# Limiting how many indirect row scatters the GpSimd queue keeps in flight, in the GNN phase and in both expert passes

A Trainium2 kernel in raw Bass, reviewed for correctness before it was run.

## The reference

~~~python
import numpy as np
import jax
import jax.numpy as jnp
def _softmax(x, axis=-1):
    return jax.nn.softmax(x, axis=axis)
def _gelu(x):
    return jax.nn.gelu(x, approximate=True)
def _silu(x):
    return jax.nn.silu(x)
def _sigmoid(x):
    return jax.nn.sigmoid(x)
def _layernorm(x, axis=-1, eps=1e-05):
    m = jnp.mean(x, axis=axis, keepdims=True)
    v = jnp.var(x, axis=axis, keepdims=True)
    return (x - m) / jnp.sqrt(v + eps)
def _scatter_add(tgt, idx, src, axis=0):
    return tgt.at[idx].add(src)
def _segment_sum(src, seg, n):
    return jax.ops.segment_sum(src, seg, n)
kernel_name = 'mk_adj_ffn_d1_adj_r2_20ecc3'
def setup_inputs(seed: int=0):
    np.random.seed(seed)
    _w = jnp.asarray
    def _rec_inputs():
        import jax
        import jax.numpy as jnp
        _gk = jax.random.key(seed)
        x = -0.0005207 + 1.001 * jax.random.normal(jax.random.fold_in(_gk, 1), (128, 128, 128), jnp.float32)
        _w = (1.0 + jnp.arange(128, dtype=jnp.float32)) ** (-0.5)
        _w = _w / _w.mean()
        _pij = jnp.clip(0.03125 * _w[:, None] * _w[None, :], 0.0, 1.0)
        _a = jax.random.uniform(jax.random.fold_in(_gk, 2), (128, 128, 128)) < _pij
        _a = jnp.logical_or(_a, jnp.swapaxes(_a, -1, -2))
        _a = jnp.logical_or(_a, jnp.eye(128, dtype=bool))
        _af = _a.astype(jnp.float32)
        _af = _af * jax.random.uniform(jax.random.fold_in(_gk, 3), (128, 128, 128), jnp.float32, 0.05, 1)
        adj = _af
        return (x, adj)
    x, adj = _rec_inputs()
    def _L0_gnn_setup():
        import jax, jax.numpy as jnp
        import numpy as np
        EPS = 1e-07
        key = jax.random.key(seed)
        k1, k2, k3, k4, k5 = jax.random.split(key, 5)
        B, L, D, U = (8, 512, 128, 128)
        seq_data = jax.random.normal(k1, (B, L, D), dtype=jnp.float32)
        graph = jax.random.uniform(k2, (B, L, L), dtype=jnp.float32)
        scale = 1.0 / np.sqrt(D)
        e_weight = jax.random.normal(k3, (D, U), dtype=jnp.float32) * scale
        Wx = jax.random.normal(k4, (U, U), dtype=jnp.float32) * scale
        Wh = jax.random.normal(k5, (U, U), dtype=jnp.float32) * scale
        b = jnp.zeros((U,), dtype=jnp.float32)
        return {'seq_data': seq_data, 'graph': graph, 'e_weight': e_weight, 'Wx': Wx, 'Wh': Wh, 'b': b}
    _L0_gnn_all = _L0_gnn_setup()
    _L0_gnn_in = {k: v for k, v in _L0_gnn_all.items() if k in ('e_weight', 'Wx', 'Wh', 'b')}
    del _L0_gnn_all
    def _L0_ffn_setup():
        import jax, jax.numpy as jnp
        import numpy as np
        B, S, H, F, E, K = (8, 2048, 128, 256, 16, 2)
        EPS = 1e-05
        key = jax.random.key(seed)
        ks = jax.random.split(key, 9)
        sc = 0.02
        return {'x': jax.random.normal(ks[0], (B, S, H), dtype=jnp.float32), 'gate_w': jax.random.normal(ks[1], (H, E), dtype=jnp.float32) * sc, 'gate_b': jnp.zeros((E,), dtype=jnp.float32), 'w1': jax.random.normal(ks[2], (E, H, F), dtype=jnp.float32) * sc, 'b1': jnp.zeros((E, F), dtype=jnp.float32), 'w2': jax.random.normal(ks[3], (E, F, H), dtype=jnp.float32) * sc, 'b2': jnp.zeros((E, H), dtype=jnp.float32), 'gamma': jnp.ones((H,), dtype=jnp.float32), 'beta': jnp.zeros((H,), dtype=jnp.float32)}
    _L0_ffn_all = _L0_ffn_setup()
    _L0_ffn_in = {k: v for k, v in _L0_ffn_all.items() if k in ('gate_w', 'gate_b', 'w1', 'b1', 'w2', 'b2', 'gamma', 'beta')}
    del _L0_ffn_all
    return {'x': x, 'adj': adj, 'L0_gnn_e_weight': _L0_gnn_in['e_weight'], 'L0_gnn_Wx': _L0_gnn_in['Wx'], 'L0_gnn_Wh': _L0_gnn_in['Wh'], 'L0_gnn_b': _L0_gnn_in['b'], 'L0_ffn_gate_w': _L0_ffn_in['gate_w'], 'L0_ffn_gate_b': _L0_ffn_in['gate_b'], 'L0_ffn_w1': _L0_ffn_in['w1'], 'L0_ffn_b1': _L0_ffn_in['b1'], 'L0_ffn_w2': _L0_ffn_in['w2'], 'L0_ffn_b2': _L0_ffn_in['b2'], 'L0_ffn_gamma': _L0_ffn_in['gamma'], 'L0_ffn_beta': _L0_ffn_in['beta']}
def reference(x, adj, L0_gnn_e_weight, L0_gnn_Wx, L0_gnn_Wh, L0_gnn_b, L0_ffn_gate_w, L0_ffn_gate_b, L0_ffn_w1, L0_ffn_b1, L0_ffn_w2, L0_ffn_b2, L0_ffn_gamma, L0_ffn_beta):
    import jax
    import jax.numpy as jnp
    def _L0_gnn_ref(seq_data, graph, e_weight, Wx, Wh, b):
        import jax, jax.numpy as jnp
        import numpy as np
        EPS = 1e-07
        beta = jnp.einsum('bld,du->blu', seq_data, e_weight)
        norm = jnp.maximum(jnp.sum(graph, axis=2), EPS)
        beta = beta / norm[:, :, None]
        agg = jnp.einsum('blu,blm->bmu', beta, graph)
        B, L, U = agg.shape
        h0 = jnp.zeros((B, U), dtype=agg.dtype)
        def step(h, x):
            h = jnp.tanh(x @ Wx + h @ Wh + b)
            return (h, h)
        _, ys = jax.lax.scan(step, h0, jnp.swapaxes(agg, 0, 1))
        return jnp.swapaxes(ys, 0, 1)
    def _L0_ffn_ref(x, gate_w, gate_b, w1, b1, w2, b2, gamma, beta):
        import jax, jax.numpy as jnp
        import numpy as np
        B, S, H, F, E, K = (8, 2048, 128, 256, 16, 2)
        EPS = 1e-05
        gate_logits = x @ gate_w + gate_b
        topk_vals, topk_idx = jax.lax.top_k(gate_logits, K)
        topk_w = jax.nn.softmax(topk_vals, axis=-1)
        h = jax.nn.relu(jnp.einsum('bsh,ehf->bsef', x, w1) + b1)
        expert_out = jnp.einsum('bsef,efh->bseh', h, w2) + b2
        sel = jnp.take_along_axis(expert_out, topk_idx[:, :, :, None], axis=2)
        moe = jnp.sum(topk_w[..., None] * sel, axis=2)
        y = x + moe
        mu = jnp.mean(y, axis=-1, keepdims=True)
        var = jnp.var(y, axis=-1, keepdims=True)
        return (y - mu) / jnp.sqrt(var + EPS) * gamma + beta
    x = x + _L0_gnn_ref(_layernorm(x, axis=-1), adj, L0_gnn_e_weight, L0_gnn_Wx, L0_gnn_Wh, L0_gnn_b)
    x = x + _L0_ffn_ref(_layernorm(x, axis=-1), L0_ffn_gate_w, L0_ffn_gate_b, L0_ffn_w1, L0_ffn_b1, L0_ffn_w2, L0_ffn_b2, L0_ffn_gamma, L0_ffn_beta)
    return x
_drawn_inputs = setup_inputs
def setup_inputs(seed=0):
    import zlib
    import numpy as np
    out = dict(_drawn_inputs(seed))
    spreads = {'L0_gnn_b': (0.0, 0.1),
     'L0_ffn_gate_b': (0.0, 0.1),
     'L0_ffn_b1': (0.0, 0.8),
     'L0_ffn_b2': (0.0, 0.267),
     'L0_ffn_gamma': (1.0, 0.2),
     'L0_ffn_beta': (0.0, 0.1)}
    factors = {'L0_ffn_w1': 3.836, 'L0_ffn_w2': 3.031}
    for name, (base, spread) in spreads.items():
        noise = np.random.default_rng([zlib.crc32(name.encode()), seed]).standard_normal(out[name].shape)
        drawn = base * np.exp(spread * noise) if base else spread * noise
        out[name] = jnp.asarray(drawn.astype(out[name].dtype))
    for name, factor in factors.items():
        out[name] = (out[name] * factor).astype(out[name].dtype)
    return out
~~~

## The kernel before

This version passed the check below.

Parts that the change does not touch are left out, as marked.

~~~python
from contextlib import ExitStack
import concourse.bass as bass
from concourse import mybir
F32 = mybir.dt.float32
BF16 = mybir.dt.bfloat16
I32 = mybir.dt.int32
U32 = mybir.dt.uint32
ALU = mybir.AluOpType
ACT = mybir.ActivationFunctionType
AX_X = mybir.AxisListType.X
P = 128
QUAD = 4
NQ = P // QUAD
SLOTS = 8
UN = 4
GNN_EPS = 1e-7
LN_EPS = 1e-5
C_RSTD, C_NMR, C_W1, C_W2, C_TOKEN, C_POS1, C_POS2, C_SPARE = range(P, P + 8)
W_A = P + 8
C_Z, C_Y = P + 8, P + 8 + P
W_B = C_Y + P
NOWHERE = 1 << 20
def build(nc, x, adj, eW, Wx, Wh, b, gate_w, gate_b, w1, b1, w2, b2, gamma, beta, out):
    NE, _, F = w1.shape
    NBLK = P + NE
    NQUAD = NBLK // QUAD
    RING = 12
    NIT = NBLK + 8
    NIN = NBLK + 4
    PAIRS = NE // 2
    REGION = P * P + 2 * P
    TAIL = PAIRS * REGION
    SHIFT = 4096
    ROWS = TAIL + NE * P
    with ExitStack() as ctx:
        def sb(name, shape, dt=F32):
            return ctx.enter_context(nc.sbuf_tensor(name, shape, dt))
        front = ExitStack()
        def fsb(name, shape, dt=F32):
            return front.enter_context(nc.sbuf_tensor(name, shape, dt))
        def sem(name):
            return ctx.enter_context(nc.semaphore(name))
        bank = [ctx.enter_context(nc.psum_tensor(f"bank{i}", [P, 512], F32)) for i in range(8)]
# ... lines 44 to 98 left out
        AX = fsb("AX", [P, P, P])
        HT = fsb("HT", [P, 2, QUAD * P])
        x2r = fsb("x2r", [P, UN, QUAD * P])
        st = fsb("st", [P, SLOTS, QUAD, W_A])
        dd = fsb("dd", [P, 2, QUAD])
        ex = fsb("ex", [P, 2, QUAD])
        den = fsb("den", [P, QUAD])
        hot = fsb("hot", [P, 2, (QUAD + 1) * 2 * NE], BF16)
        picked = fsb("picked", [P, QUAD * 2, NE])
        x1T = fsb("x1T", [P, 2, QUAD * P])
        bnb = fsb("bnb", [P, SLOTS, QUAD, 6])
        mv = fsb("mv", [P, SLOTS, QUAD, 2])
        nrm = fsb("nrm", [P, SLOTS, QUAD])
        sc = fsb("sc", [P, 5, 2 * QUAD])
        scq = fsb("scq", [P, SLOTS, QUAD])
        bnb2 = fsb("bnb2", [P, 2, QUAD, 6])
        ve2 = fsb("ve2", [P, 2, QUAD])
        lgs = fsb("lgs", [P, 2, QUAD, NE])
        mvs = fsb("mvs", [P, 2, QUAD, 2])
        mx8 = fsb("mx8", [P, 2, QUAD, 8])
        ix8 = fsb("ix8", [P, 2, QUAD, 8], U32)
        s_ld = [sem(f"s_ld{i}") for i in range(SLOTS)]
        s_x2 = [sem(f"s_x2{i}") for i in range(UN)]
        s_w = sem("s_w")
        s_const = sem("s_const")
        s_scq = sem("s_scq")
        s_prep = sem("s_prep")
        s_prepe = sem("s_prepe")
        s_bn = sem("s_bn")
        s_st = sem("s_st")
        s_pc = sem("s_pc")
        s_xs = sem("s_xs")
        s_m1 = sem("s_m1")
        s_ae = sem("s_ae")
        s_rn = sem("s_rn")
        s_th = sem("s_th")
        s_ht = sem("s_ht")
        s_x1 = sem("s_x1")
        s_b2 = sem("s_b2")
        s_v2 = sem("s_v2")
        s_pr = sem("s_pr")
        s_r2 = sem("s_r2")
        s_keep = sem("s_keep")
        s_xt = sem("s_xt")
        s_xe = sem("s_xe")
        s_lg = sem("s_lg")
        s_l1 = sem("s_l1")
        s_l2 = sem("s_l2")
        s_mx = sem("s_mx")
        s_ix = sem("s_ix")
        s_kt = sem("s_kt")
        s_fill = sem("s_fill")
        s_fv = sem("s_fv")
        s_sct = [sem(f"s_sct{i}") for i in range(SLOTS)]
        s_dd, s_ex, s_w1, s_hot, s_nm, s_cnt, s_pos, s_sel, s_red, s_d, s_den, s_chain = (
            sem("s_" + k) for k in ("dd", "ex", "w1", "hot", "nm", "cnt", "pos", "sel", "red", "d", "den", "chain"))
        padded, starts, tables = sem("padded"), sem("starts"), sem("tables")
        padded_b, coded, s_row = sem("padded_b"), sem("coded"), sem("s_row")
        r_w, r_c, r_pool, r_b2, w2_ok = (sem(k) for k in ("r_w", "r_c", "r_pool", "r_b2", "w2_ok"))
        dram_a = nc.dram_tensor("rows_by_first", [ROWS, W_A], F32)
        dram_b = nc.dram_tensor("rows_by_second", [ROWS, W_B], F32)
        x_bt = x.rearrange("b l d -> l b d")
        a_bt = adj.rearrange("b l m -> l b m")
        block = front.enter_context(nc.Block())
        def hold(eng, semaphore, value):
            value = value if isinstance(value, int) else eng.to_reg(value)
            eng.wait_ge(s_const, 1)
            eng.wait_ge(semaphore, value)
        regs = {}
        def numbers(eng, table, most=NE - 1):
            n = regs[id(eng)] = regs.get(id(eng), 0) + 1
            four = [eng.alloc_register(f"expert{n}_{j}") for j in range(QUAD)]
            eng.reg_load(four, table)
            return [bass.RuntimeValue.of_register_unchecked(k).with_bounds(min_val=0, max_val=most) for k in four]
        def pad(eng, e0):
            for e in (e0, e0 + 4):
                for row in numbers(eng, padi[0:1, e:e + 4], ROWS - P):
                    eng.dma_start(dram_a.ap()[bass.ds(row, P), :], filler[:, 0:W_A]).then_inc(padded, 16)
        def pad_b(eng):
            for e in range(0, NE, 4):
                for row in numbers(eng, padi[0:1, NE + e:NE + e + 4], ROWS - P):
                    eng.dma_start(dram_b.ap()[bass.ds(row, P), :], filler[:, :]).then_inc(padded_b, 16)
        limit = {}
        def scatter(dst, idx, src, n):
            return nc.gpsimd.indirect_dma_start(dst, bass.IndirectOffsetOnAxis(ap=idx, axis=0), src, None,
                                                bounds_check=limit[n], oob_is_err=False)
        def beyond(q, n):
            return not (isinstance(q, int) and q < n)
        def quads(eng, body, n=UN):
            for u in range(n):
                body(u, u)
            with eng.Fori(1, NQ // n) as J:
                for u in range(n):
                    body(n * J + u, u)
        @block.sync
        def _(sp):
            for dst, src in ((eW_sb[:, :], eW), (Wx_sb[:, :], Wx), (Wh_sb[:, :], Wh),
                             (gw_sb[:, :], gate_w), (bcol[:, :], b.rearrange("(u o) -> u o", o=1)),
                             (gb_bc[:, :], gate_b.rearrange("(o e) -> o e", o=1).broadcast_to([P, NE]))):
                sp.dma_start(dst, src).then_inc(s_w, 16)
            def batches(q, u):
                if beyond(q, SLOTS):
                    sp.wait_ge(s_m1, q - SLOTS + 1)
                sp.dma_start(xq[:, u, :].rearrange("p (b d) -> p b d", b=QUAD),
                             x_bt[:, bass.ds(QUAD * q, QUAD), :]).then_inc(s_ld[u], 16)
                sp.dma_start(aq[:, u, :].rearrange("p (b d) -> p b d", b=QUAD),
                             a_bt[:, bass.ds(QUAD * q, QUAD), :]).then_inc(s_ld[u], 16)
            def tiles(q, u):
                if beyond(q, UN):
                    sp.wait_ge(s_x1, q - UN + 1)
                sp.dma_start(x2r[:, u, :].rearrange("p (i d) -> p i d", i=QUAD),
                             x[:, bass.ds(QUAD * q, QUAD), :]).then_inc(s_x2[u], 16)
            def filled(dst, w, n):
                return sp.dma_start(dst.rearrange("(i p) w -> p i w", p=P),
                                    filler[:, 0:w].rearrange("p (o w) -> p o w", o=1).broadcast_to([P, n, w]))
            quads(sp, batches, SLOTS)
            for u in range(UN):
                tiles(u, u)
            for k in range(3):
                sp.dma_start(b2k[k * NE:(k + 1) * NE, :], b2).then_inc(r_b2, 16)
            sp.dma_start(W2[:, :, :, :], w2.rearrange("e (c f) h -> f e c h", c=2)).then_inc(r_b2, 16)
            sp.wait_ge(s_fv, 1)
            filled(dram_a.ap()[TAIL:ROWS, :], W_A, NE).then_inc(s_fill, 16)
            for u in range(UN):
                tiles(UN + u, u)
            filled(dram_b.ap()[TAIL:ROWS, :], W_B, NE).then_inc(s_fill, 16)
            sp.dma_start(W1b[:, :, 0:F], w1.rearrange("e h f -> h e f")).then_inc(r_w, 16)
            for c in range(2):
                sp.dma_start(W1b[:, :, F + c], b1.rearrange("e (c f) -> c f e", c=2)[c],
                             allow_slow_non_contiguous=True).then_inc(r_w, 16)
            for dst, src in ((gm_bc, gamma), (bt_bc, beta)):
                sp.dma_start(dst[:, :], src.rearrange("(o e) -> o e", o=1).broadcast_to([P, P])).then_inc(r_w, 16)
            with sp.Fori(2, NQ // UN) as J:
                for u in range(UN):
                    tiles(UN * J + u, u)
            sp.wait_ge(starts, 1)
            pad(sp, 0)
        @block.gpsimd
        def _(pool):
            g = nc.gpsimd
            g.memset(ident[:, :], 0.0).then_inc(s_pc, 1)
            g.memset(mhalf[:, :], -0.5)
            g.memset(eps_ln[:, :], LN_EPS)
            pool.wait_ge(s_pc, 1)
            g.affine_select(out=ident[:, :], in_=ident[:, :], compare_op=ALU.not_equal, fill=1.0, base=0,
                            pattern=[[-1, P]], channel_multiplier=1).then_inc(s_pc, 1)
            pool.wait_ge(s_pc, 2)
            g.tensor_scalar(center[:, :], ident[:, :], -1.0 / P, None, ALU.add).then_inc(s_const, 1)
            g.memset(filler[:, :], 0.0).then_inc(s_pc, 1)
            pool.wait_ge(s_pc, 3)
            g.iota(filler[:, C_TOKEN:C_TOKEN + 1].bitcast(I32), [[0, 1]], base=NOWHERE, channel_multiplier=1)
            g.iota(filler[:, C_POS2:C_POS2 + 1].bitcast(I32), [[0, 1]], base=NOWHERE,
                   channel_multiplier=1).then_inc(s_fv, 1)
            g.memset(st[:, :, :, C_SPARE], 0.0).then_inc(s_row, 1)
            def scale(q, u):
                if u % 2 == 0:
                    return
                n = 3 * ((q + 1) // 2)
                pool.wait_ge(s_st, q + 1)
                g.tensor_tensor(sc[:, 1, :], mv[:, u - 1:u + 1, :, 1].rearrange("p u j -> p (u j)"), eps_ln[:, :], ALU.add)
                g.tensor_scalar(sc[:, 0, :], nrm[:, u - 1:u + 1, :].rearrange("p u j -> p (u j)"), GNN_EPS, None,
                                ALU.max).then_inc(s_pc, 1)
                pool.wait_ge(s_pc, n + 1)
                g.tensor_tensor(sc[:, 2, :], sc[:, 0, :], sc[:, 1, :], ALU.mult).then_inc(s_pc, 1)
                pool.wait_ge(s_pc, n + 2)
                g.tensor_tensor(sc[:, 3, :], sc[:, 0, :], sc[:, 2, :], ALU.mult).then_inc(s_pc, 1)
                pool.wait_ge(s_pc, n + 3)
                if beyond(q, SLOTS):
                    pool.wait_ge(s_xs, q - SLOTS + 1)
                g.tensor_tensor(scq[:, u - 1:u + 1, :].rearrange("p u j -> p (u j)"), sc[:, 3, :], mhalf[:, :],
                                ALU.pow).then_inc(s_scq, 2)
            def rstd(q, u):
                h = u % 2
                pool.wait_ge(s_v2, q + 1)
                g.tensor_tensor(st[:, u, :, C_RSTD], ve2[:, h, :], mhalf[:, 0:QUAD], ALU.pow).then_inc(s_r2, 1)
            def send(q, u):
                hold(pool, s_d, q + 1)
                for j in range(QUAD):
                    scatter(dram_a.ap(), st[:, u, j, C_POS1:C_POS1 + 1].bitcast(I32), st[:, u, j, :],
                            ROWS).then_inc(s_sct[u], 16)
            quads(pool, scale, SLOTS)
            pool.wait_ge(s_row, 1)
            for n in (P * P, ROWS):
                limit[n] = pool.to_reg(n - 1)
            g.memset(ones[:, :], 1.0).then_inc(r_pool, 1)
            g.memset(tri[:, :], 1.0).then_inc(r_pool, 1)
            g.memset(posr[:, :, :, :], 0.0).then_inc(r_pool, 1)
            pool.wait_ge(r_pool, 3)
            g.affine_select(out=tri[:, :], in_=tri[:, :], compare_op=ALU.is_gt, fill=0.0, base=0,
                            pattern=[[1, P]], channel_multiplier=-1)
            g.iota(iota_e[:, :], [[0, 2 * QUAD], [1, NE]], base=0, channel_multiplier=0,
                   allow_small_or_imprecise_dtypes=True)
            ends = posr[:, 1, QUAD, :].rearrange("p (r k o) -> p r k o", r=2, o=2)
            g.iota(ends[:, :, :, 0], [[0, 2], [REGION, PAIRS]], base=0, channel_multiplier=0,
                   allow_small_or_imprecise_dtypes=True)
            g.iota(ends[:, :, :, 1], [[0, 2], [-REGION, PAIRS]], base=1 - REGION, channel_multiplier=0,
                   allow_small_or_imprecise_dtypes=True).then_inc(r_pool, 1)
            g.iota(tok[:, :], [[1, P]], base=0, channel_multiplier=P).then_inc(r_pool, 1)
            pool.wait_ge(r_pool, 5)
            g.tensor_copy(base[:, :], posr[:, 1, QUAD, :]).then_inc(r_c, 1)
            def rest():
                g.iota(iota_b[:, :], [[P, 2]], base=0, channel_multiplier=1,
                       allow_small_or_imprecise_dtypes=True)
                g.memset(et_pe[:, :, :], 0)
                g.memset(et_act[:, :, :], 0)
                g.memset(sel[:, :, :], 0.0).then_inc(r_pool, 1)
                pool.wait_ge(r_pool, 6)
                for k in range(3):
                    g.affine_select(out=sel[:, :, :], in_=sel[:, :, :], compare_op=ALU.not_equal, fill=1.0,
                                    base=-NE * k, pattern=[[-1, NE], [0, P]],
                                    channel_multiplier=1).then_inc(r_pool, 1)
                    pool.wait_ge(r_pool, 7 + k)
            rest()
            def turn(q, u):
                if beyond(q, 1):
                    rstd(q - 1, (u - 1) % SLOTS)
                if beyond(q, 3):
                    send(q - 3, (u - 3) % SLOTS)
            quads(pool, turn, SLOTS)
            rstd(NQ - 1, SLOTS - 1)
            for k in range(3):
                send(NQ - 3 + k, SLOTS - 3 + k)
        @block.tensor
        def _(pe):
            mm = nc.tensor.matmul
            pe.wait_ge(s_w, 16 * 6)
            pe.wait_ge(s_const, 1)
            mm(bank[7][:, 0:P], eW_sb[:, :], center[:, :], start=True, stop=True).then_inc(s_prep, 1)
            pe.wait_ge(s_prepe, 1)
            mm(bank[7][:, P:2 * P], eWcT[:, :], Wx_sb[:, :], start=True, stop=True)
            mm(bank[7][:, 2 * P:2 * P + NE], center[:, :], gw_sb[:, :], start=True, stop=True).then_inc(s_prep, 1)
            pe.wait_ge(s_prepe, 2)
            def agg(q, u):
                pe.wait_ge(s_xs, q + 1)
                if beyond(q, 2):
                    pe.wait_ge(s_ae, q - 1)
                for j in range(QUAD):
                    i = mm(ps_agg[u % 2][:, j * P:(j + 1) * P], xs[:, u % 2, j * P:(j + 1) * P],
                           aq[:, u, j * P:(j + 1) * P], start=True, stop=True)
                i.then_inc(s_m1, 1)
            def turn_h(q, u):
                if beyond(q, 1):
                    pe.wait_ge(s_x1, q)
                for j in range(QUAD):
                    i = nc.tensor.transpose(ps_ht[:, j * P:(j + 1) * P], HT[:, u % 2, j * P:(j + 1) * P], ident[:, :])
                i.then_inc(s_ht, 1)
            def turn_x(q, u):
                pe.wait_ge(s_x1, q + 1)
                if beyond(q, 1):
                    pe.wait_ge(s_xe, q)
                for j in range(QUAD):
                    i = nc.tensor.transpose(ps_xt[:, j * P:(j + 1) * P], st[:, u % SLOTS, j, 0:P],
                                            ident[:, :])
                i.then_inc(s_xt, 1)
            def logits(q, u):
                pe.wait_ge(s_xe, q + 1)
                if beyond(q, 1):
                    pe.wait_ge(s_l1, q)
                for j in range(QUAD):
                    i = mm(ps_lg[:, j * NE:(j + 1) * NE], x1T[:, u % 2, j * P:(j + 1) * P], gwc[:, :],
                           start=True, stop=True)
# ... lines 360 to 375 left out
            def steps(q, u):
                for k in range(QUAD):
                    if k or beyond(q, 1):
                        pe.wait_ge(s_th, QUAD * q + k)
                        h = (u if k else u - 1) % 2
                        mm(ps_rnn[u % 2][:, k * P:(k + 1) * P], Wh_sb[:, :],
                           HT[:, h, ((k - 1) % QUAD) * P:((k - 1) % QUAD + 1) * P], start=False, stop=True,
                           skip_group_check=True).then_inc(s_rn, 1)
                    if k == 0 and not (isinstance(q, int) and q == NQ - 1):
                        fresh(q + 1, u + 1)
                    if k == 1 and beyond(q, 1):
                        turn_h(q - 1, u - 1)
                    if k == 2 and beyond(q, 3):
                        count(q - 3, u - 3)
                    if k == 2 and beyond(q, 2):
                        logits(q - 2, u - 2)
                    if k == 3 and beyond(q, 1):
                        turn_x(q - 1, u - 1)
            quads(pe, agg, SLOTS)
# ... lines 395 to 418 left out
        def _(act):
# ... lines 420 to 452 left out
            def steps(q, u):
                for k in range(QUAD):
                    if k == 0 and beyond(q, 2):
                        act.wait_ge(s_ht, q - 1)
                    act.wait_ge(s_rn, QUAD * q + k + 1)
                    a(HT[:, u % 2, k * P:(k + 1) * P], ps_rnn[u % 2][:, k * P:(k + 1) * P], ACT.Tanh,
                      bias=bcol[:, :]).then_inc(s_th, 1)
                    if k == 0 and beyond(q, 2):
                        x1T_out(q - 2, u - 2)
                    if k == 1 and beyond(q, 3):
                        exps(q - 3, u - 3)
            quads(act, first, SLOTS)
# ... lines 465 to 474 left out
        def _(dve):
# ... lines 476 to 488 left out
            def tile_a(q, u):
                dve.wait_ge(s_ht, q + 1)
                dve.wait_ge(s_x2[u % UN], 16 * (q - u % UN) // UN + 16)
                if beyond(q, SLOTS):
                    dve.wait_ge(s_sct[u], 64 * (q - u) // SLOTS)
                v.tensor_tensor(st[:, u, :, 0:P], ps_ht[:, :].rearrange("p (i d) -> p i d", i=QUAD),
                                x2r[:, u % UN, :].rearrange("p (i d) -> p i d", i=QUAD), ALU.add).then_inc(s_x1, 1)
# ... lines 496 to 500 left out
            def tile_b2(q, u):
                if beyond(q, 2):
                    hold(dve, s_nm, q - 1)
                hold(dve, s_b2, q + 1)
                for j in range(QUAD):
                    i = v.bn_aggr(mvs[:, u % 2, j, :], bnb2[:, u % 2, j, :])
# ... lines 507 to 526 left out
            def gate_3(q, u):
                h = u % 2
                if beyond(q, 2):
                    hold(dve, s_hot, q - 1)
                hold(dve, s_l2, q + 1)
                for j in range(QUAD):
                    i = v.max(mx8[:, h, j, :], lgs[:, h, j, :])
                i.then_inc(s_mx, 1)
            def gate_4(q, u):
                h = u % 2
                hold(dve, s_mx, q + 1)
                for j in range(QUAD):
                    i = v.max_index(ix8[:, h, j, :], mx8[:, h, j, :], lgs[:, h, j, :])
# ... lines 540 to 594 left out
            B = 3 * NE
# ... lines 596 to 621 left out
            def turn(q, u):
# ... lines 623 to 625 left out
                for part, lag in order:
                    if beyond(q, lag) and not (isinstance(q, int) and q - lag >= NQ):
                        part(q - lag, (u - lag) % SLOTS)
            quads(dve, turn, SLOTS)
# ... lines 630 to 658 left out
                            ALU.add).then_inc(coded, 1)
            dve.wait_ge(coded, 2)
            link(v.tensor_copy(vi[:, :, :], bank[7][0:1, :].rearrange("p (r i) -> p r i", r=2)[:, :, 0:NIN]))
            link(v.tensor_scalar(ei[:, :, :], vi[:, :, :], SHIFT.bit_length() - 1, None, ALU.arith_shift_right))
            v.tensor_scalar(si[:, :, :], vi[:, :, :], SHIFT - 1, None, ALU.bitwise_and)
            v.tensor_scalar(et_act[:, :, 0:NIN], ei[:, :, :], NE - 1, None, ALU.min)
            link(v.tensor_scalar(et_pe[:, :, 2:NIN + 2], ei[:, :, :], NE - 1, None, ALU.min))
            v.tensor_scalar(sti[:, :, :], si[:, :, :], float(P), None, ALU.mult).then_inc(tables, 1)
        front.close()
        R = sb("R", [P, RING, QUAD, W_B])
        xT = sb("xT", [P, 2, QUAD * P])
        wr = sb("wr", [P, 2, QUAD, F + 2])
        hs = sb("hs", [P, 2, 2, 2 * P])
        fsc = sb("fsc", [P, 2, QUAD])
        fst = sb("fst", [P, QUAD, 6])
        fmv = sb("fmv", [P, QUAD, 2])
        fve = sb("fve", [P, QUAD])
        fsd = sb("fsd", [P, QUAD])
        frs = sb("frs", [P, QUAD])
        e_beta = sem("e_beta")
        e_ld = [sem(f"e_ld{i}") for i in range(RING)]
        e_sc = [sem(f"e_sc{i}") for i in range(RING)]
        e_z, e_zt, e_xe, e_wc, e_h, e_r0, e_r1, e_o, e_acc, e_bn, e_ag, e_ve, e_sd, e_f1, e_f2, e_fin, e_rs = (
            sem("e_" + k) for k in ("z", "zt", "xe", "wc", "h", "r0", "r1", "o", "acc", "bn", "ag", "ve", "sd", "f1",
                                    "f2", "fin", "rs"))
        out_rows = out.rearrange("b l d -> (b l) d")
        ps_z, ps_h, ps_o = bank[0], (bank[1:3], bank[3:5]), bank[5:7]
        scrap = sb("scrap", [P, 1])
        def loads_of(r, G, u):
            return 64 * (G - u) // RING + 64
        with nc.Block() as block:
            def passes(eng, body):
                for r in range(2):
                    n = NQUAD // RING
                    for u in range(RING):
                        body(r, u, u + NQUAD * r, u, False)
                    with eng.Fori(1, n - 1) as J:
                        for u in range(RING):
                            body(r, RING * J + u, RING * J + u + NQUAD * r, u, False)
                    for u in range(RING):
                        q = NQUAD - RING + u
                        body(r, q, q + NQUAD * r, u, u == RING - 1)
            @block.sync
            def _(sp):
                def quad(r, q, G, u, last):
                    if not (isinstance(G, int) and G < RING):
                        sp.wait_ge(e_sc[u], 64 * (G - u) // RING)
                    rows = numbers(sp, sti[0:1, r, bass.ds(QUAD * q, QUAD)], ROWS - P)
                    for j, row in enumerate(rows):
                        if r == 0:
                            sp.dma_start(R[:, u, j, 0:W_A], dram_a.ap()[bass.ds(row, P), :]).then_inc(e_ld[u], 16)
                        else:
                            sp.dma_start(R[:, u, j, :], dram_b.ap()[bass.ds(row, P), :]).then_inc(e_ld[u], 16)
                sp.wait_ge(tables, 1)
                for u in range(SLOTS):
                    sp.wait_ge(s_sct[u], 64 * NQ // SLOTS)
                sp.wait_ge(s_fill, 32)
                sp.wait_ge(padded, 16 * NE)
                for r in range(2):
                    if r == 0:
                        for u in range(RING):
                            quad(r, u, u, u, False)
                        pad_b(sp)
                    else:
                        sp.wait_ge(padded_b, 16 * NE)
                        for u in range(RING):
                            sp.wait_ge(e_sc[u], 64 * NQUAD // RING)
                    with sp.Fori(1 - r, NQUAD // RING) as J:
                        for u in range(RING):
                            quad(r, RING * J + u, RING * J + u + NQUAD * r, u, False)
                for u in range(RING):
                    sp.wait_ge(e_sc[u], 64 * 2 * NQUAD // RING)
            @block.gpsimd
            def _(pool):
                g = nc.gpsimd
                def quad(r, q, G, u, last):
                    for j in range(QUAD):
                        if r == 0:
                            if j == 0:
                                hold(pool, e_beta, G + 1)
                            if j % 2 == 0:
                                hold(pool, e_acc, 2 * G + j // 2 + 1)
                            scatter(dram_b.ap(), R[:, u, j, C_POS2:C_POS2 + 1].bitcast(I32), R[:, u, j, :],
                                    ROWS).then_inc(e_sc[u], 16)
                        else:
                            if j == 0:
                                hold(pool, e_fin, G - NQUAD + 1)
                            scatter(out_rows, R[:, u, j, C_TOKEN:C_TOKEN + 1].bitcast(I32), R[:, u, j, C_Y:W_B],
                                    P * P).then_inc(e_sc[u], 16)
                passes(pool, quad)
            @block.tensor
            def _(pe):
                mm = nc.tensor.matmul
                pe.wait_ge(r_w, 16 * 5)
                pe.wait_ge(r_pool, 9)
                pe.wait_ge(w2_ok, 3 * NQ)
                pe.wait_ge(tables, 1)
                def turn(r, G, u):
                    if r:
                        pe.wait_ge(e_ld[u], loads_of(r, G, u))
                    else:
                        pe.wait_ge(e_z, G + 1)
                    if not (isinstance(G, int) and G < 1):
                        pe.wait_ge(e_xe, G)
                    for j in range(QUAD):
                        i = nc.tensor.transpose(ps_z[:, j * P:(j + 1) * P], R[:, u, j, C_Z:C_Y],
                                                ident[:, :])
                    i.then_inc(e_zt, 1)
                def first(G, u, h):
                    if h == 0:
                        pe.wait_ge(e_xe, G + 1)
                    pe.wait_ge(e_wc, 2 * G + h + 1)
                    for c in range(2):
                        for j in range(2 * h, 2 * h + 2):
                            i = mm(ps_h[c][h][:, (j % 2) * P:(j % 2 + 1) * P], wr[:, u % 2, j, c * P:(c + 1) * P],
                                   xT[:, u % 2, j * P:(j + 1) * P], start=True, stop=True)
                    i.then_inc(e_h, 1)
                def second(r, G, h, e):
                    n = 2 * G + h
                    if not (isinstance(G, int) and G < 1):
                        pe.wait_ge(e_acc, n - 1)
                    if not r:
                        pe.wait_ge(e_r0, n + 1)
                    pe.wait_ge(e_r1, n + 1)
                    for k in range(2):
                        o = ps_o[h][:, k * P:(k + 1) * P]
                        mm(o, sel[:, bass.ds(e[k], 1), :].rearrange("p o m -> p (o m)"), b2s[:, :], start=True,
                           stop=False, skip_group_check=True)
                        for c in range(2):
                            i = mm(o, hs[:, h, c, k * P:(k + 1) * P],
                                   W2[:, bass.ds(e[k], 1), c, :].rearrange("p o f -> p (o f)"), start=False,
                                   stop=c == 1, skip_group_check=True)
                    i.then_inc(e_o, 1)
                def experts(r, q):
                    return numbers(pe, et_pe[0:1, r, bass.ds(QUAD * q, QUAD)])
                def quad(r, q, G, u, last):
                    start = isinstance(q, int) and q == 0
                    if start:
                        turn(r, G, u)
                    first(G, u, 0)
                    e = experts(r, q)
                    if not start:
                        second(r, G - 1, 1, e[0:2])
                    first(G, u, 1)
                    if not last:
                        turn(r, G + 1, (u + 1) % RING)
                    second(r, G, 0, e[2:4])
                    if last:
                        second(r, G, 1, experts(r, q + 1))
                passes(pe, quad)
            @block.scalar
            def _(act):
                a = nc.scalar.activation
                act.wait_ge(tables, 1)
                act.wait_ge(r_w, 16 * 5)
                def turn_out(G, u):
                    act.wait_ge(e_zt, G + 1)
                    nc.scalar.copy(xT[:, u % 2, :], ps_z[:, :]).then_inc(e_xe, 1)
                def weights(r, q, G, u, j, e):
                    if j == 0 and not (isinstance(G, int) and G < 2):
                        act.wait_ge(e_h, 2 * G - 2)
                        if r == 0 or (isinstance(q, int) and q < 2):
                            act.wait_ge(e_r0, 2 * G - 2)
                        act.wait_ge(e_r1, 2 * G - 2)
                    i = nc.scalar.copy(wr[:, u % 2, j, :], W1b[:, bass.ds(e, 1), :].rearrange("p o f -> p (o f)"))
                    if j % 2:
                        i.then_inc(e_wc, 1)
                def relu(r, G, u, h):
                    n = 2 * G + h
                    act.wait_ge(e_h, n + 1)
                    if not (isinstance(G, int) and G < 1):
                        act.wait_ge(e_o, n - 1)
                    for c in range(2) if r else range(1, 2):
# ... lines 832 to 835 left out
                def root(G):
                    n = G - NQUAD
                    act.wait_ge(e_ve, n + 1)
                    if not (isinstance(n, int) and n < 1):
                        act.wait_ge(e_rs, n)
                    a(fsd[:, :], fve[:, :], ACT.Sqrt).then_inc(e_sd, 1)
                def experts(r, q):
                    return numbers(act, et_act[0:1, r, bass.ds(QUAD * q, QUAD)])
                def quad(r, q, G, u, last):
                    start = isinstance(q, int) and q == 0
                    if start:
                        for j, e in enumerate(experts(r, q)):
                            weights(r, q, G, u, j, e)
                        turn_out(G, u)
                    e = None if last else experts(r, q + 1)
                    v = (u + 1) % RING
                    relu(r, G, u, 0)
                    if not last:
                        weights(r, q + 1, G + 1, v, 0, e[0])
                        weights(r, q + 1, G + 1, v, 1, e[1])
                    relu(r, G, u, 1)
                    if not last:
                        turn_out(G + 1, v)
                        weights(r, q + 1, G + 1, v, 2, e[2])
                        weights(r, q + 1, G + 1, v, 3, e[3])
                    if r == 1 and not start:
                        root(G - 1)
                    if last and r == 1:
                        root(G)
                passes(act, quad)
            @block.vector
            def _(dve):
# ... lines 868 to 876 left out
                def relu(G, u, h):
                    n = 2 * G + h
                    dve.wait_ge(e_h, n + 1)
                    if not (isinstance(G, int) and G < 1):
                        dve.wait_ge(e_o, n - 1)
                    for k in range(2):
# ... lines 883 to 896 left out
                def norm_a(G, u):
                    m = G - NQUAD
                    hold(dve, e_acc, 2 * G + 2)
                    for j in range(QUAD):
                        i = v.bn_stats(fst[:, j, :], R[:, u, j, C_Y:W_B])
                    i.then_inc(e_bn, 1)
                    hold(dve, e_bn, m + 1)
                    v.memset(scrap[:, :], 0.0)
                    for j in range(QUAD):
# ... lines 906 to 928 left out
                def quad(r, q, G, u, last):
                    start = isinstance(q, int) and q == 0
                    before = (u - 1) % RING
                    if start and r == 0:
                        zed(r, G, u)
                    if not last and r == 0:
                        zed(r, G + 1, (u + 1) % RING)
                    if not r:
                        relu(G, u, 0)
                    if not start:
                        share(r, G - 1, before, 1)
                        if r:
                            norm_a(G - 1, before)
                    if not r:
                        relu(G, u, 1)
                        add_beta(G, u)
                    share(r, G, u, 0)
                    if r and not start:
                        norm_b(G - 1, before)
                    if last:
# ... lines 949 to 953 left out
_INS = ['x', 'adj', 'L0_gnn_e_weight', 'L0_gnn_Wx', 'L0_gnn_Wh', 'L0_gnn_b', 'L0_ffn_gate_w', 'L0_ffn_gate_b',
        'L0_ffn_w1', 'L0_ffn_b1', 'L0_ffn_w2', 'L0_ffn_b2', 'L0_ffn_gamma', 'L0_ffn_beta']
def kernel(**inputs):
# ... lines 957 to 962 left out
    for name in _INS:
        a = _np.ascontiguousarray(inputs[name])
        arrays[f"in_{name}_dram"] = a
        args.append(nc.dram_tensor(f"in_{name}_dram", a.shape, _mybir.dt.from_np(a.dtype), kind="ExternalInput").ap())
    args.append(nc.dram_tensor("out_0_dram", inputs['x'].shape, F32, kind="ExternalOutput").ap())
# ... lines 968 to 971 left out
~~~

## The change

The change caps the number of indirect scatters outstanding on the GpSimd queue at two. A helper, `few`, runs before each scatter and holds the queue until the scatter two places earlier has landed, reading the completion semaphores that already exist per slot (`s_sct`) and per ring entry (`e_sc`). The third and fourth scatters of a quad look at their own quad's semaphore, and the first two look at the previous quad's. Addresses, data and the other engines' waits stay as they were.

~~~diff
--- before.py
+++ after.py
@@ -181,8 +181,13 @@
         limit = {}
         def scatter(dst, idx, src, n):
             return nc.gpsimd.indirect_dma_start(dst, bass.IndirectOffsetOnAxis(ap=idx, axis=0), src, None,
                                                 bounds_check=limit[n], oob_is_err=False)
+        def few(n, u, j, slots, landed):
+            if j >= 2:
+                hold(nc.gpsimd, landed[u], 64 * (n - u) // slots + 16 * (j - 1))
+            elif not (isinstance(n, int) and n < 1):
+                hold(nc.gpsimd, landed[(u - 1) % slots], 64 * (n - 1 - (u - 1) % slots) // slots + 16 * (j + 3))
         def beyond(q, n):
             return not (isinstance(q, int) and q < n)
         def quads(eng, body, n=UN):
             for u in range(n):
@@ -273,8 +278,9 @@
                 g.tensor_tensor(st[:, u, :, C_RSTD], ve2[:, h, :], mhalf[:, 0:QUAD], ALU.pow).then_inc(s_r2, 1)
             def send(q, u):
                 hold(pool, s_d, q + 1)
                 for j in range(QUAD):
+                    few(q, u, j, SLOTS, s_sct)
                     scatter(dram_a.ap(), st[:, u, j, C_POS1:C_POS1 + 1].bitcast(I32), st[:, u, j, :],
                             ROWS).then_inc(s_sct[u], 16)
             quads(pool, scale, SLOTS)
             pool.wait_ge(s_row, 1)
@@ -737,13 +743,15 @@
                             if j == 0:
                                 hold(pool, e_beta, G + 1)
                             if j % 2 == 0:
                                 hold(pool, e_acc, 2 * G + j // 2 + 1)
+                            few(G, u, j, RING, e_sc)
                             scatter(dram_b.ap(), R[:, u, j, C_POS2:C_POS2 + 1].bitcast(I32), R[:, u, j, :],
                                     ROWS).then_inc(e_sc[u], 16)
                         else:
                             if j == 0:
                                 hold(pool, e_fin, G - NQUAD + 1)
+                            few(G, u, j, RING, e_sc)
                             scatter(out_rows, R[:, u, j, C_TOKEN:C_TOKEN + 1].bitcast(I32), R[:, u, j, C_Y:W_B],
                                     P * P).then_inc(e_sc[u], 16)
                 passes(pool, quad)
             @block.tensor
~~~

## The check

The check is the build for the chip, then a run in the instruction-level simulator with its race detector on. The run must end, and the outputs must be finite and agree with the reference within bounds. The ways it can end:

A. it passes
B. a data race: two accesses to the same memory (SBUF, PSUM or DRAM) that nothing orders, a PSUM bank conflict among them
C. a semaphore race: a wait that different increments can meet, or an increment or clear that is not ordered with a wait and can change what the wait sees
D. deadlock or hang: instructions wait on each other for ever, whether the build finds the cycle, the simulator stops, or the run times out
E. NaN or inf turns up in an output or on the way
F. wrong values: finite, but they differ from the reference by more than the check allows
G. a read of memory that was never written or still holds another tile's data, or an access out of bounds
H. the build refuses the kernel: no space, an operand or instruction that the hardware rules do not allow, or a check of the builder such as low-precision accumulation
I. the chip stops the program with an error

## The review, before the run

**What changed.** Only waits on the GpSimd stream are added. No buffer, bank, shape, dtype or index moves, so numerics, space and addressing stay as in the passing version.

**Count arithmetic.** Each quad adds 4 × 16 = 64 to one semaphore.
- For `j >= 2` the target is `64 * (n - u) // slots + 16 * (j - 1)`: base + 16 for j = 2 and base + 32 for j = 3.
- For `j < 2` the target sits on the previous quad's semaphore, at base + 48 for j = 0 and base + 64 for j = 1.
- With u = 0, `(u - 1) % slots` is slots − 1 and `n - 1 - (slots - 1)` is n − slots, the right earlier trip.
- In `send`, q − 3 with (u − 3) % 8 keeps n − u a multiple of 8. The tail calls (29..31 with u = 5..7) do too.
- In the passes, G = 36 with u = 0 gives `e_sc[11]` ≥ 128 + 48 = 176, against 192 issued in pass 0. This is right.
- n = 0 skips its j < 2 wait, so nothing waits for a scatter never issued.

**Deadlock.** Every target counts only scatters that GpSimd has already issued. They need nothing further from that stream, so the waits are always met. `rstd` is delayed but not blocked.

**Builder.** `hold(nc.gpsimd, ...)` names the engine that `scatter` already uses. The register expressions have the form of `64 * (q - u) // SLOTS`, already in use. `s_const` outlives the front phase.

**Buffer reuse.** DVE still waits for all of a slot's scatters: `dve.wait_ge(s_sct[u], 64 * (q - u) // SLOTS)`. SP still waits for `e_sc[u]` at multiples of 64 before reloading `R`. These full counts are unambiguous, and memory ordering is no weaker than before.

**Least trusted place: the partial counts.** Take the first quad, n = 0, u = 0.
- Scatters j = 0 and j = 1 go out with no wait between them, and both do `.then_inc(s_sct[u], 16)` on `s_sct[0]`.
- At j = 2 the queue waits for `s_sct[0]` ≥ 16 while 32 units are in flight.
- Nothing orders the two completions. Either scatter's increment, or a mixture, can satisfy the wait, although the code means the j = 0 scatter.

The Trainium skill's DMA page describes this case. A DMA's 16 is made of separate increments from engines that finish independently. With two DMAs in flight on one semaphore, the later one's early completions can fill the earlier one's count. Sharing the GpSimd queue does not order their completions.

The same fault recurs elsewhere:
- At j = 3 the wait is base + 32 with j = 1 and j = 2 possibly outstanding.
- At the next quad's j = 0 the wait is base + 48 on the previous semaphore, with j = 2 and j = 3 possibly outstanding.
- Only j = 1's base + 64 asks for everything issued on its semaphore.
- Both passes repeat the pattern on `e_sc`.

The DMA waits visible in the earlier code ask for everything issued so far: `16 * 6` on `s_w`, 32 on `s_fill`, `16 * NE` on `padded`, and a whole 64 per trip in `loads_of`. The per-slot semaphore arrays make that possible. `few` breaks that discipline.

No data depends on these waits, so values would stay right in the simulator. A detector that checks semaphores would still object to a wait with two unordered candidates, first at `send(0, 0)` with j = 2. The way out is that the detector treats completions on one GpSimd queue as FIFO, in which case the version passes. A separate semaphore per in-flight parity, waited on in full, would remove the doubt.

Chances: A 27%, B 2%, C 65%, D 2%, E 0.5%, F 1%, G 0.5%, H 1.5%, I 0.5%.

Forecast: C

## The result

The version failed with a semaphore race.

~~~text
SemaphoreRace: Pool (I-503) waits for semaphore $142 s_sct0 >= 16, which can be met by Pool (I-499) (incremented it to 16) and also by Pool (I-500) (incremented it to 32): on hardware the wait may pass after either.
~~~

## The repair

A later version passed the same check. Against the failing version:

~~~diff
--- before.py
+++ after.py
@@ -143,19 +143,19 @@
         s_xe = sem("s_xe")
         s_lg = sem("s_lg")
         s_l1 = sem("s_l1")
         s_l2 = sem("s_l2")
         s_mx = sem("s_mx")
         s_ix = sem("s_ix")
         s_kt = sem("s_kt")
         s_fill = sem("s_fill")
         s_fv = sem("s_fv")
-        s_sct = [sem(f"s_sct{i}") for i in range(SLOTS)]
+        s_sct = [sem("s_sct_even"), sem("s_sct_odd")]
         s_dd, s_ex, s_w1, s_hot, s_nm, s_cnt, s_pos, s_sel, s_red, s_d, s_den, s_chain = (
             sem("s_" + k) for k in ("dd", "ex", "w1", "hot", "nm", "cnt", "pos", "sel", "red", "d", "den", "chain"))
         padded, starts, tables = sem("padded"), sem("starts"), sem("tables")
         padded_b, coded, s_row = sem("padded_b"), sem("coded"), sem("s_row")
         r_w, r_c, r_pool, r_b2, w2_ok = (sem(k) for k in ("r_w", "r_c", "r_pool", "r_b2", "w2_ok"))
         dram_a = nc.dram_tensor("rows_by_first", [ROWS, W_A], F32)
         dram_b = nc.dram_tensor("rows_by_second", [ROWS, W_B], F32)
         x_bt = x.rearrange("b l d -> l b d")
         a_bt = adj.rearrange("b l m -> l b m")
@@ -176,23 +176,21 @@
                     eng.dma_start(dram_a.ap()[bass.ds(row, P), :], filler[:, 0:W_A]).then_inc(padded, 16)
         def pad_b(eng):
             for e in range(0, NE, 4):
                 for row in numbers(eng, padi[0:1, NE + e:NE + e + 4], ROWS - P):
                     eng.dma_start(dram_b.ap()[bass.ds(row, P), :], filler[:, :]).then_inc(padded_b, 16)
         limit = {}
         def scatter(dst, idx, src, n):
             return nc.gpsimd.indirect_dma_start(dst, bass.IndirectOffsetOnAxis(ap=idx, axis=0), src, None,
                                                 bounds_check=limit[n], oob_is_err=False)
-        def few(n, u, j, slots, landed):
-            if j >= 2:
-                hold(nc.gpsimd, landed[u], 64 * (n - u) // slots + 16 * (j - 1))
-            elif not (isinstance(n, int) and n < 1):
-                hold(nc.gpsimd, landed[(u - 1) % slots], 64 * (n - 1 - (u - 1) % slots) // slots + 16 * (j + 3))
+        def few(n, j, landed):
+            if j >= 2 or not (isinstance(n, int) and n < 1):
+                hold(nc.gpsimd, landed[j % 2], 32 * n + 16 * (j // 2))
         def beyond(q, n):
             return not (isinstance(q, int) and q < n)
         def quads(eng, body, n=UN):
             for u in range(n):
                 body(u, u)
             with eng.Fori(1, NQ // n) as J:
                 for u in range(n):
                     body(n * J + u, u)
         @block.sync
@@ -273,21 +271,21 @@
                 g.tensor_tensor(scq[:, u - 1:u + 1, :].rearrange("p u j -> p (u j)"), sc[:, 3, :], mhalf[:, :],
                                 ALU.pow).then_inc(s_scq, 2)
             def rstd(q, u):
                 h = u % 2
                 pool.wait_ge(s_v2, q + 1)
                 g.tensor_tensor(st[:, u, :, C_RSTD], ve2[:, h, :], mhalf[:, 0:QUAD], ALU.pow).then_inc(s_r2, 1)
             def send(q, u):
                 hold(pool, s_d, q + 1)
                 for j in range(QUAD):
-                    few(q, u, j, SLOTS, s_sct)
+                    few(q, j, s_sct)
                     scatter(dram_a.ap(), st[:, u, j, C_POS1:C_POS1 + 1].bitcast(I32), st[:, u, j, :],
-                            ROWS).then_inc(s_sct[u], 16)
+                            ROWS).then_inc(s_sct[j % 2], 16)
             quads(pool, scale, SLOTS)
             pool.wait_ge(s_row, 1)
             for n in (P * P, ROWS):
                 limit[n] = pool.to_reg(n - 1)
             g.memset(ones[:, :], 1.0).then_inc(r_pool, 1)
             g.memset(tri[:, :], 1.0).then_inc(r_pool, 1)
             g.memset(posr[:, :, :, :], 0.0).then_inc(r_pool, 1)
             pool.wait_ge(r_pool, 3)
             g.affine_select(out=tri[:, :], in_=tri[:, :], compare_op=ALU.is_gt, fill=0.0, base=0,
@@ -490,19 +488,20 @@
                 dve.wait_ge(s_bn, q + 1)
                 v.tensor_reduce(nrm[:, u, :], aq[:, u, :].rearrange("p (b d) -> p b d", b=QUAD), AX_X, ALU.add)
                 for j in range(QUAD):
                     i = v.bn_aggr(mv[:, u, j, :], bnb[:, u, j, :])
                 i.then_inc(s_st, 1)
             def tile_a(q, u):
                 dve.wait_ge(s_ht, q + 1)
                 dve.wait_ge(s_x2[u % UN], 16 * (q - u % UN) // UN + 16)
                 if beyond(q, SLOTS):
-                    dve.wait_ge(s_sct[u], 64 * (q - u) // SLOTS)
+                    for sent in s_sct:
+                        dve.wait_ge(sent, 32 * (q - SLOTS + 1))
                 v.tensor_tensor(st[:, u, :, 0:P], ps_ht[:, :].rearrange("p (i d) -> p i d", i=QUAD),
                                 x2r[:, u % UN, :].rearrange("p (i d) -> p i d", i=QUAD), ALU.add).then_inc(s_x1, 1)
             def tile_b(q, u):
                 dve.wait_ge(s_x1, q + 1)
                 for j in range(QUAD):
                     i = v.bn_stats(bnb2[:, u % 2, j, :], st[:, u, j, 0:P])
                 i.then_inc(s_b2, 1)
             def tile_b2(q, u):
                 if beyond(q, 2):
@@ -677,19 +676,19 @@
         hs = sb("hs", [P, 2, 2, 2 * P])
         fsc = sb("fsc", [P, 2, QUAD])
         fst = sb("fst", [P, QUAD, 6])
         fmv = sb("fmv", [P, QUAD, 2])
         fve = sb("fve", [P, QUAD])
         fsd = sb("fsd", [P, QUAD])
         frs = sb("frs", [P, QUAD])
         e_beta = sem("e_beta")
         e_ld = [sem(f"e_ld{i}") for i in range(RING)]
-        e_sc = [sem(f"e_sc{i}") for i in range(RING)]
+        e_sc = [sem("e_sc_even"), sem("e_sc_odd")]
         e_z, e_zt, e_xe, e_wc, e_h, e_r0, e_r1, e_o, e_acc, e_bn, e_ag, e_ve, e_sd, e_f1, e_f2, e_fin, e_rs = (
             sem("e_" + k) for k in ("z", "zt", "xe", "wc", "h", "r0", "r1", "o", "acc", "bn", "ag", "ve", "sd", "f1",
                                     "f2", "fin", "rs"))
         out_rows = out.rearrange("b l d -> (b l) d")
         ps_z, ps_h, ps_o = bank[0], (bank[1:3], bank[3:5]), bank[5:7]
         scrap = sb("scrap", [P, 1])
         def loads_of(r, G, u):
             return 64 * (G - u) // RING + 64
         with nc.Block() as block:
@@ -702,63 +701,64 @@
                         for u in range(RING):
                             body(r, RING * J + u, RING * J + u + NQUAD * r, u, False)
                     for u in range(RING):
                         q = NQUAD - RING + u
                         body(r, q, q + NQUAD * r, u, u == RING - 1)
             @block.sync
             def _(sp):
                 def quad(r, q, G, u, last):
                     if not (isinstance(G, int) and G < RING):
-                        sp.wait_ge(e_sc[u], 64 * (G - u) // RING)
+                        for sent in e_sc:
+                            sp.wait_ge(sent, 32 * (G - RING + 1))
                     rows = numbers(sp, sti[0:1, r, bass.ds(QUAD * q, QUAD)], ROWS - P)
                     for j, row in enumerate(rows):
                         if r == 0:
                             sp.dma_start(R[:, u, j, 0:W_A], dram_a.ap()[bass.ds(row, P), :]).then_inc(e_ld[u], 16)
                         else:
                             sp.dma_start(R[:, u, j, :], dram_b.ap()[bass.ds(row, P), :]).then_inc(e_ld[u], 16)
                 sp.wait_ge(tables, 1)
-                for u in range(SLOTS):
-                    sp.wait_ge(s_sct[u], 64 * NQ // SLOTS)
+                for sent in s_sct:
+                    sp.wait_ge(sent, 32 * NQ)
                 sp.wait_ge(s_fill, 32)
                 sp.wait_ge(padded, 16 * NE)
                 for r in range(2):
                     if r == 0:
                         for u in range(RING):
                             quad(r, u, u, u, False)
                         pad_b(sp)
                     else:
                         sp.wait_ge(padded_b, 16 * NE)
-                        for u in range(RING):
-                            sp.wait_ge(e_sc[u], 64 * NQUAD // RING)
+                        for sent in e_sc:
+                            sp.wait_ge(sent, 32 * NQUAD)
                     with sp.Fori(1 - r, NQUAD // RING) as J:
                         for u in range(RING):
                             quad(r, RING * J + u, RING * J + u + NQUAD * r, u, False)
-                for u in range(RING):
-                    sp.wait_ge(e_sc[u], 64 * 2 * NQUAD // RING)
+                for sent in e_sc:
+                    sp.wait_ge(sent, 32 * 2 * NQUAD)
             @block.gpsimd
             def _(pool):
                 g = nc.gpsimd
                 def quad(r, q, G, u, last):
                     for j in range(QUAD):
                         if r == 0:
                             if j == 0:
                                 hold(pool, e_beta, G + 1)
                             if j % 2 == 0:
                                 hold(pool, e_acc, 2 * G + j // 2 + 1)
-                            few(G, u, j, RING, e_sc)
+                            few(G, j, e_sc)
                             scatter(dram_b.ap(), R[:, u, j, C_POS2:C_POS2 + 1].bitcast(I32), R[:, u, j, :],
-                                    ROWS).then_inc(e_sc[u], 16)
+                                    ROWS).then_inc(e_sc[j % 2], 16)
                         else:
                             if j == 0:
                                 hold(pool, e_fin, G - NQUAD + 1)
-                            few(G, u, j, RING, e_sc)
+                            few(G, j, e_sc)
                             scatter(out_rows, R[:, u, j, C_TOKEN:C_TOKEN + 1].bitcast(I32), R[:, u, j, C_Y:W_B],
-                                    P * P).then_inc(e_sc[u], 16)
+                                    P * P).then_inc(e_sc[j % 2], 16)
                 passes(pool, quad)
             @block.tensor
             def _(pe):
                 mm = nc.tensor.matmul
                 pe.wait_ge(r_w, 16 * 5)
                 pe.wait_ge(r_pool, 9)
                 pe.wait_ge(w2_ok, 3 * NQ)
                 pe.wait_ge(tables, 1)
                 def turn(r, G, u):
~~~

## Which parts matter

Each of these was run through the same check:

- only the part of the repair at lines 152 to 152 (from `s_sct = [sem(f"s_sct{i}") for i in range(SLOTS)]`) of the failing version: was refused by the build ("IndexError: list index out of range /   line 323, in _: quads(pool, turn, SLOTS) /   line 194, in quads: body(u, u)")
- only the part of the repair at lines 499 to 686 (from `dve.wait_ge(s_sct[u], 64 * (q - u) // SLOTS)`) of the failing version: was refused by the build ("IndexError: list index out of range /   line 977, in kernel: build(nc, *args) /   line 708, in build: @block.sync")
- the repair without its part at lines 152 to 152 (from `s_sct = [sem(f"s_sct{i}") for i in range(SLOTS)]`) of the failing version: deadlocked ("DeadlockException: Deadlock detected! / simulate(): machine quiescent with 7 timeline(s) still parked — deadlock: /   core 0 I-1259: parked on SemWait { wait: SyncWait { sync_type: semaphore, id: 126, ant_name: Some("s_x1"), wait_mode: sem_ge_reg, wait_value: None, wait_reg: Some("PE_tmp_1160") }, receive_overhead_ns: 12 }")
- the repair without its part at lines 185 to 284 (from `def few(n, u, j, slots, landed):`) of the failing version: was refused by the build ("IndexError: list index out of range /   line 323, in _: quads(pool, turn, SLOTS) /   line 194, in quads: body(u, u)")
- the repair without its part at lines 499 to 686 (from `dve.wait_ge(s_sct[u], 64 * (q - u) // SLOTS)`) of the failing version: was refused by the build ("IndexError: list index out of range /   line 633, in _: quads(dve, turn, SLOTS) /   line 195, in quads: body(n * J + u, u)")
- the repair without its part at lines 711 to 720 (from `sp.wait_ge(e_sc[u], 64 * (G - u) // RING)`) of the failing version: was refused by the build ("IndexError: list index out of range /   line 975, in kernel: build(nc, *args) /   line 706, in build: @block.sync")

## Why

**The fault.** It lies in `few` together with the increments `.then_inc(s_sct[u], 16)`. All four scatters of a quad add to one semaphore, and `few` waits for part of that sum while two scatters are outstanding.

**How the message comes about.** In `send(0, 0)` both n and u are 0.
- j = 0 and j = 1 skip the wait because `isinstance(n, int) and n < 1` holds. Both scatters go out, each adding 16 to `s_sct[0]`.
- At j = 2 the target is `64 * (n - u) // slots + 16 * (j - 1)` = 0 + 16.
- The tool names this wait: `s_sct0 >= 16`. It can be met by I-499, which took the count to 16, or by I-500, which took it to 32. The values identify these as the j = 0 and j = 1 scatters, and I-503 as the j = 2 hold.

No wait makes j = 1 start after j = 0 has landed, so a count of 16 does not say which scatter finished. By the same arithmetic j = 3 (base + 32) and the next quad's j = 0 (base + 48) are ambiguous too. Only j = 1 (base + 64) asks for everything issued on its semaphore. The `e_sc` calls have the same form, but the message shown names none of them.

**What removes it.** Three changes act together:
- `s_sct = [sem("s_sct_even"), sem("s_sct_odd")]`, and likewise `e_sc`;
- increments on `s_sct[j % 2]` and `e_sc[j % 2]`;
- the wait `hold(nc.gpsimd, landed[j % 2], 32 * n + 16 * (j // 2))`.

Before scatter (n, j), exactly 2n + j // 2 scatters have gone out on that parity. The target, 16 times that number, is therefore the full count issued. Each semaphore has at most one scatter in flight, and two overall, which keeps the intended cap. This cures the fault: each parity's increments now form a chain, and any multiple of 16 names one scatter.

**What follows from it.** The DVE waits `32 * (q - SLOTS + 1)` and the SP waits `32 * (G - RING + 1)`, `32 * NQ` and `32 * NQUAD` restate the old full-slot waits in the new counting. They do not address the race, but the new layout needs them. They may ask for less than has been issued, and stay unambiguous because of the chain.

**What the part runs show.** Neither of the two parts run alone works, and none of the four parts left out in turn could be spared; the part in the GpSimd passes was not tried. Most fail at build with `IndexError: list index out of range`, from eight- or twelve-way indices on a two-element list.

Without the line-152 part, `s_sct` still has eight entries but only the first two are incremented. By the code the holder is DVE's `tile_a`: its `for sent in s_sct` wait, first active at q = 8, comes before its `.then_inc(s_x1, 1)`. It cannot get past `s_sct[2]`. The one parked instruction that the message prints, of seven parked timelines, waits on `s_x1` through a `PE_tmp` register. This deadlock belongs to the half-applied repair, not to the original fault.

**Not settled.** No part run reaches the semaphore race again, so the arithmetic, not isolation, ties the cure to these lines. No run repaired the `s_sct` half alone, so nothing shows that the `e_sc` half would have been reported. Removing `few` gives the earlier version, which passed but without the cap.

## On a chip

The wait could really pass early: the Trainium skill's DMA page (DMA: Bandwidth & Descriptors) says that a DMA's 16 consists of separate increments, and that two DMAs in flight on one semaphore can fill each other's count. By the code the harm would be a loosened cap, with more than two scatters in flight, not wrong data, because DVE and SP still wait for whole multiples of 64 before reusing `st` and `R`. Nothing shown says whether exceeding the cap of two hurts this kernel.

## The review in hindsight

The forecast was right, and it named the exact place: `send(0, 0)` at j = 2, target 16, with 32 units in flight. The deciding step was to compare each of the four targets with what had been issued on the same semaphore at that moment. That marked j = 2, j = 3 and the next j = 0 as partial and j = 1 as full.

Its suggested cure, one semaphore per parity waited on in full, is the form of the repair that passed.

One weakness is the 27% left for a pass, on the idea that the detector might treat completions on one GpSimd queue as FIFO. The review had already said that sharing the queue does not order completions, and it cited nothing for the exception.

## What to carry to other kernels

When a change limits DMAs in flight by waiting on a shared completion semaphore, write down for each wait the target and the total that may have been issued on that semaphore by the time the wait passes. If the target is smaller, and nothing made the later DMAs wait for the earlier ones, the wait does not name one DMA, even when all come from one queue. Use one semaphore per in-flight slot and wait for its full count, as the Trainium skill's DMA page advises. Then recount every other wait on the semaphores that were re-laid, since here each half-applied repair that was run was refused by the build or deadlocked.
